# A change to a kernel

A Trainium2 kernel in raw Bass. Each change is traced through the code before it is run; then its result is given, and at the end why.

## The inputs

From the reference program:

~~~python
kernel_name = 'mk_xattn_ffn_d1_seqx_r8_f9c058'
~~~

The reference program's inputs, by name, type and shape:

~~~text
x: float32 [16, 56, 128]
ctx_1024: float32 [16, 1500, 128]
mask_BxSxS2_bf1: bool [16, 56, 1500]
L0_xattn_Wq: float32 [16, 128, 64]
L0_xattn_Wk: float32 [16, 128, 64]
L0_xattn_Wv: float32 [16, 128, 64]
L0_xattn_Wo: float32 [1024, 128]
L0_ffn_ln1_w: float32 [128]
L0_ffn_ln2_w: float32 [128]
L0_ffn_wq: float32 [128, 128]
L0_ffn_wk: float32 [128, 64]
L0_ffn_wv: float32 [128, 64]
L0_ffn_wo: float32 [128, 128]
L0_ffn_router_w: float32 [128, 8]
L0_ffn_w_gate: float32 [8, 128, 448]
L0_ffn_w_up: float32 [8, 128, 448]
L0_ffn_w_down: float32 [8, 448, 128]
~~~

## The kernel

This version passes the check below. Parts that the changes do not touch are left out, as marked.

~~~python
from contextlib import ExitStack
import concourse.bass as bass
from concourse import mybir
ALU = mybir.AluOpType
ACT = mybir.ActivationFunctionType
AX_X = mybir.AxisListType.X
F32 = mybir.dt.float32
F32R = mybir.dt.float32r
BF16 = mybir.dt.bfloat16
I32 = mybir.dt.int32
U8 = mybir.dt.uint8
B, SQ, D = 16, 56, 128
SK = 1500
H, DH = 16, 64
KT = 125
NT = SK // KT
HALF = H // 2 * SQ
COLS = H * SQ
HP = H // 2
KV = 8
SMALL = 12
HA, DA, E, M = 16, 8, 8, 448
DUOS, WIDE = E // 2, 2 * M
# ... lines 24 to 31 stand in the diff
AW = 2 * (2 * DA + 2)
EARLY = 4
SPLIT_AT = (3, 6, 9)
RMS_EPS = 1e-6
SCALE_A = float(1.0 / DA ** 0.5)
PAIRS = B // 2
ROW2 = 64
ROWS = ROW2 + SQ
CH = 500
NCH = SK // CH
# ... lines 42 to 45 left out
HEADS_FOLD = 4
TILES, TR = 7, 128
MAIN, REST = 2 * SQ, 8
TILES_OF = (4, 3)
CHUNKS = TILES * NCH
UNITS = 2 * NT
SLOTS = 11
NP = 4
# ... lines 54 to 63 left out
TURN_BANKS = (0, 5)
def xattn_ffn_kernel(nc: bass.Bass, t, out):
    ctx, cross, attention, folding = ExitStack(), ExitStack(), ExitStack(), ExitStack()
    with ctx:
        def kept(name, shape, dtype=F32):
            return ctx.enter_context(nc.sbuf_tensor(name, shape, dtype))
        def sb(name, shape, dtype=F32):
            return cross.enter_context(nc.sbuf_tensor(name, shape, dtype))
        def early(name, shape, dtype=F32):
            return folding.enter_context(nc.sbuf_tensor(name, shape, dtype))
        def own(name, shape, dtype=F32):
            return attention.enter_context(nc.sbuf_tensor(name, shape, dtype))
        def sem(name):
            return ctx.enter_context(nc.semaphore(name))
        x_rows = kept("x_rows", [128, PAIRS, D])
        ident = kept("ident", [128, 128])
        stats = kept("stats", [128, PAIRS, 6])
        moments = kept("moments", [128, PAIRS, 2])
        nrm = kept("nrm", [128, 4, PAIRS])
        attn_w = {n: kept(f"attn_{n}", [D, D]) for n in ("q", "q_turned", "k", "k_turned", "v", "o")}
        router = kept("router", [D, E])
        ln_w = kept("ln_w", [D, 2])
        cos_t, sin_t = kept("cos_t", [D, ROW2]), kept("sin_t", [D, ROW2])
        head_sel = kept("head_sel", [D, HA])
        v_sel = kept("v_sel", [2 * SQ, D])
# ... lines 89 to 110 left out
        o_pair = sb("o_pair", [D, H, 128])
        w_q = early("w_q", [2 * DH, 2, HEADS_FOLD, D])
        w_k = early("w_k", [2 * DH, 2, HEADS_FOLD, D])
        xn = early("xn", [128, PAIRS, D])
        folding.close()
        p_rows |= {s: sb(f"p_rows{s}", [TR, SK]) for s in (7, 8, 9, 10)}
        cross.close()
        z = kept("z", [128, PAIRS, D])
        zn = kept("zn", [128, PAIRS, D])
        hT = kept("hT", [D, PAIRS * 128])
# ... lines 121 to 127 stand in the diff
        causal_f = own("causal_f", [SQ, COLS])
        causal = own("causal", [SQ, COLS], BF16)
        ident_b = own("ident_b", [SQ, ROWS], BF16)
        v_heads = own("v_heads", [2 * SQ, B, HA // 2, 2 * DA + 2])
        k_heads = [own(f"k_heads{i}", [D, HA, SQ]) for i in range(4)]
        att_max = own("att_max", [128, PAIRS, HA])
        att_inv = own("att_inv", [128, PAIRS, HA])
        ao = [own(f"ao{i}", [128, D]) for i in range(2)]
        aoT = [own(f"aoT{i}", [D, ROWS]) for i in range(2)]
        att = [own(f"att{i}", [128, HA, SQ]) for i in range(3)]
        attT = [own(f"attT{i}", [2 * SQ, HA // 2, ROWS]) for i in range(2)]
        attention.close()
        h_hi, h_lo = kept("h_hi", [D, PAIRS * 128], F32R), kept("h_lo", [D, PAIRS * 128], F32R)
        gates = kept("gates", [128, PAIRS, E])
        gate_max, gate_sum = kept("gate_max", [128, PAIRS]), kept("gate_sum", [128, PAIRS])
        above, same = kept("above", [128, PAIRS, E, E]), kept("same", [128, PAIRS, E, E])
        rank = kept("rank", [128, PAIRS, E])
# ... lines 145 to 156 stand in the diff
        down_lo = [kept(f"down_lo{i}", [MT, NM, D], F32R) for i in range(2)]
        def bank(name):
            return ctx.enter_context(nc.psum_tensor(name, [128, 512], F32))
        scores = [bank(f"scores{i}") for i in range(2)]
        outT = [bank(f"outT{i}") for i in range(2)]
        pT = [bank(f"pT{i}") for i in range(2)]
        misc = [bank(f"misc{i}") for i in range(2)]
        bank = scores + outT + pT + misc
        s_x = sem("s_x")
        s_wqk, s_wvo, s_const = sem("s_wqk"), sem("s_wvo"), sem("s_const")
# ... lines 167 to 190 left out
        s_zn, s_hT, s_hT_sb = sem("s_zn"), sem("s_hT"), sem("s_hT_sb")
        s_qk, s_rope, s_v, s_v_sb = sem("s_qk"), sem("s_rope"), sem("s_v"), sem("s_v_sb")
        s_kh, s_att, s_att_sub, s_att_exp = sem("s_kh"), sem("s_att"), sem("s_att_sub"), sem("s_att_exp")
        s_attT, s_attT_sb, s_ao, s_ao_sb = sem("s_attT"), sem("s_attT_sb"), sem("s_ao"), sem("s_ao_sb")
        s_aoT, s_aoT_sb, s_wo, s_z = sem("s_aoT"), sem("s_aoT_sb"), sem("s_wo"), sem("s_z")
        s_zn2, s_h2, s_h_hi, s_h_lo = sem("s_zn2"), sem("s_h2"), sem("s_h_hi"), sem("s_h_lo")
        s_h2_sb = sem("s_h2_sb")
        s_logits, s_lmax, s_lexp, s_gates = sem("s_logits"), sem("s_lmax"), sem("s_lexp"), sem("s_gates")
        s_gT, s_gT_hi, s_gT_lo = sem("s_gT"), sem("s_gT_hi"), sem("s_gT_lo")
        s_up_raw, s_down_raw, s_sel = sem("s_up_raw"), sem("s_down_raw"), sem("s_sel")
# ... lines 201 to 214 stand in the diff
        def query_parts(tile, pair, k, two):
            g, folded = FOLD_ORDER[k], misc[k % 2][:, 0:HEADS_FOLD * ROWS].rearrange("p (h n) -> p h n", n=ROWS)
            rows = folded[:, :, ROW2 * two:ROW2 * two + SQ]
            whole = HEADS_FOLD if g < 3 else 2
            parts = [(tile[:, 2 * g:2 * g + whole // 2, 0:MAIN].rearrange("p t (h n) -> p t h n", h=2),
                      rows[:, 0:whole, :].rearrange("p (t h) n -> p t h n", h=2))]
            if g == 3:
                parts.append((tile[:, :, MAIN:TR].rearrange("p t (h n) -> p h t n", h=2),
                              rows[:, 2:4, :].rearrange("p h (t n) -> p h t n", n=REST)))
            return parts
        @block.sync
        def _(sp):
            sp.wait_ge(s_set, 1)
            for half in range(2):
                sp.dma_start(x_rows[ROW2 * half:ROW2 * half + SQ, :, :],
                             t["x"].rearrange("(t two) q d -> two q t d", two=2)[half]).then_inc(s_x, 16)
# ... lines 231 to 252 left out
            for k, name in enumerate(("wvT", "wo")):
# ... lines 254 to 271 left out
            for c, name in ((causal_f, "causal"), (rank_tri, "rank_tri"), (expert_sel_f, "expert_sel")):
                sp.dma_start(c[:], t[name]).then_inc(s_mixed, 16)
            for e in range(DUOS):
# ... lines 275 to 278 left out
            for c in range(2):
                sp.wait_ge(s_final, c + 1)
                for half in range(2):
                    sp.dma_start(out.rearrange("(t two) q d -> two q t d", two=2)[half][:, 4 * c:4 * c + 4],
                                 z[ROW2 * half:ROW2 * half + SQ, 4 * c:4 * c + 4, :]).then_inc(s_out, 16)
            sp.wait_ge(s_out, 64)
        @block.tensor
        def _(pe):
            banks = scores + outT
            def fold_weights(which, g):
                part, rows = g in (1, 2), slice(DH * (g >= 2), DH * (g >= 2) + DH)
                w1, w2 = (w_vo[:, 0], w_vo[:, 1]) if which else (w_q, w_k)
                if which:
# ... lines 292 to 296 left out
                o = misc[g % 2] if which else banks[g]
                for k in range(HEADS_FOLD):
                    mm = nc.tensor.matmul(o[:, k * D:(k + 1) * D], w1[rows, part, k, :], w2[rows, part, k, :],
                                          start=True, stop=True)
                mm.then_inc(s_fold, 1)
            def fold_queries(pair, k):
# ... lines 303 to 305 left out
                elif pair >= 2:
                    pe.wait_ge(s_y_add, pair - 1)
                for i in range(HEADS_FOLD):
                    mm = nc.tensor.matmul(misc[k % 2][:, i * ROWS:(i + 1) * ROWS], a_w[:, HEADS_FOLD * g + i, :],
                                          xnT[:, pair, 0:ROWS], start=True, stop=True)
                mm.then_inc(s_q, 1)
            def score(b, d):
                i, c, n = d // NCH, d % NCH, CHUNKS * b + d
                q, ks = b % 2, slice(c * CH, c * CH + CH)
# ... lines 315 to 324 left out
            def turn(b, u):
                half, j, n = u // NT, u % NT, UNITS * b + u
                if j == 0:
                    pe.wait_ge(s_p, TILES * b + (TILES_OF[0], TILES)[half])
                if n >= 2:
                    pe.wait_ge(s_p_lo, n - 1)
                for i in range(TILES_OF[half]):
                    slot = (TILES * b + TILES_OF[0] * half + i) % SLOTS
                    mm = nc.tensor.transpose(pT[n % 2][0:KT, i * TR:(i + 1) * TR], p_rows[slot][:, j * KT:(j + 1) * KT],
                                             ident[:])
                mm.then_inc(s_pT, 1)
            def weigh(n):
                b, u = n // UNITS, n % UNITS
                half, j, q, w = u // NT, u % NT, b % 2, n % NP
                vs, cols = slice(j * D, (j + 1) * D), TILES_OF[half] * TR
                o = outT[half][:, 0:cols]
                if u == 0:
                    pe.wait_ge(s_v_lo, 2 * (b + 1))
                if j == 0 and b:
                    pe.wait_ge(s_o, 2 * b - 1 + half)
# ... lines 345 to 348 left out
            def project(pair, k):
# ... lines 350 to 352 left out
                for h in range(HEADS_OUT * k, HEADS_OUT * (k + 1)):
                    mm = nc.tensor.matmul(misc[0][0:ROWS, 0:D], o_pair[:, h, 0:ROWS], b_w[:, h, :],
                                          start=(h == 0), stop=(h == H - 1))
                if k == len(PROJECT_AT) - 1:
                    mm.then_inc(s_y, 1)
            def step(b):
                last = b == B - 1
                for u in range(UNITS):
                    turn(b, u)
                    if u < CHUNKS and not last:
# ... lines 363 to 365 left out
                    if b == 0 and u in WEIGHTS_FOLD_AT:
                        fold_weights(1, WEIGHTS_FOLD_AT.index(u))
                    if b % 2 == 0 and b and u in PROJECT_AT:
                        project(b // 2 - 1, PROJECT_AT.index(u))
# ... lines 370 to 373 left out
                    if u == TURN_ROWS_AT and last:
                        turn_rows(0, s_zn, s_hT)
                    if u in QK_AT and last:
                        query_key(0, QK_AT.index(u))
            def turn_rows(c, done, sem_, at=None):
                for i in range(4 * c, 4 * c + 4):
                    pe.wait_ge(done, i + 1)
                    mm = nc.tensor.transpose(bank[TURN_BANKS[c] if at is None else at][:, i % 4 * 128:i % 4 * 128 + 128],
                                             zn[:, i, :], ident[:])
                mm.then_inc(sem_, 1)
            def query_key(c, k):
# ... lines 385 to 389 left out
                nc.tensor.matmul(bank[QK_BANKS[c][k]][:], attn_w[("k", "k_turned", "q", "q_turned")[k]][:],
# ... lines 391 to 394 left out
            for i in range(PAIRS):
                pe.wait_ge(s_xn, i + 1)
                mm = nc.tensor.transpose(pT[i // 4][:, (i % 4) * D:(i % 4) * D + D], xn[:, i, :], ident[:])
                if i % 4 == 3:
                    mm.then_inc(s_xT, 1)
# ... lines 400 to 409 left out
            def batch(tile, b):
                return tile[:, ROW2 * b:ROW2 * b + SQ]
            def values(c):
# ... lines 413 to 415 left out
                for b in range(8 * c, 8 * c + 8):
                    mm = nc.tensor.matmul(bank[6 + b // 4 % 2][0:2 * SQ, b % 4 * D:b % 4 * D + D],
                                          hT_twice[:, b, :], attn_w["v"][:], start=True, stop=True)
                    if b % 4 == 3:
                        mm.then_inc(s_v, 1)
            def attend(i):
# ... lines 422 to 426 left out
                for c in range(2):
                    nc.tensor.matmul(bank[2 * (i % 2) + c][0:ROWS, 0:HALF], ident_b[:],
                                     causal[:, c * HALF:(c + 1) * HALF], start=True, stop=False)
                for h in range(2):
                    b = 2 * i + h
                    pe.wait_ge(s_kh, b + 1)
                    for c in range(2):
                        mm = nc.tensor.matmul(bank[2 * (i % 2) + c][ROW2 * h:ROW2 * h + SQ, 0:HALF], batch(qT, b),
                                              k_heads[b % 4][:, HP * c:HP * (c + 1), :], start=False, stop=True)
                mm.then_inc(s_att, 1)
            def turn_attention(i):
# ... lines 438 to 440 left out
                for hp in range(HA // 2):
                    mm = nc.tensor.transpose(bank[4 + hp // 4][0:2 * SQ, hp % 4 * ROWS:hp % 4 * ROWS + ROWS],
                                             att[i % 3][0:ROWS, 2 * hp:2 * hp + 2, :], ident[0:ROWS, 0:ROWS])
                mm.then_inc(s_attT, 1)
            def weigh_values(i):
# ... lines 446 to 450 left out
                for hp in range(HA // 2):
                    mm = nc.tensor.matmul(bank[out_banks(i)[0]][0:ROWS, AW * hp:AW * (hp + 1)], attT[i % 2][:, hp, :],
                                          v_heads[:, 2 * i:2 * i + 2, hp, :], start=True, stop=True)
                mm.then_inc(s_ao, 1)
            def turn_output(i):
# ... lines 456 to 458 left out
                nc.tensor.transpose(bank[out_banks(i)[1]][:, 0:ROWS], ao[i % 2][0:ROWS, :], ident[0:ROWS, 0:ROWS]) \
                    .then_inc(s_aoT, 1)
            def project_output(i):
                pe.wait_ge(s_aoT_sb, i + 1)
                nc.tensor.matmul(bank[out_banks(i)[2]][0:ROWS, 128:256], aoT[i % 2][:], attn_w["o"][:],
# ... lines 464 to 469 left out
            for i in range(PAIRS + 1):
# ... lines 471 to 478 left out
                elif 1 < i < PAIRS:
# ... lines 480 to 491 left out
            for i in (PAIRS - 2, PAIRS - 1):
                project_output(i)
            for c in range(2):
                turn_rows(c, s_zn2, s_h2, 4 + c)
            for i in range(PAIRS):
                pe.wait_ge(s_h2_sb, i // 4 + 1)
                mm = nc.tensor.matmul(bank[6][0:ROWS, E * i:E * i + E], hT[:, 128 * i:128 * i + ROWS], router[:],
                                      start=True, stop=True)
            mm.then_inc(s_logits, 1)
# ... lines 501 to 514 stand in the diff
                if n % (2 * NM) == 0:
# ... lines 516 to 524 stand in the diff
                    nc.tensor.matmul(o, up_hi[e % 2][:, k, ms], columns(h_hi, half), start=True, stop=False)
                    nc.tensor.matmul(o, up_hi[e % 2][:, k, ms], columns(h_lo, half), start=False, stop=False)
                    nc.tensor.matmul(o, up_lo[e % 2][:, k, ms], columns(h_hi, half), start=False, stop=True) \
                        .then_inc(sem_, 1)
            def down(n):
# ... lines 530 to 544 stand in the diff
                mm.then_inc(s_moe, 1)
            hidden(0)
            hidden(1)
            pe.wait_ge(s_gates, 1)
            for i in range(PAIRS):
                mm = nc.tensor.transpose(bank[4 + i // 4][0:E, i % 4 * 128:i % 4 * 128 + ROWS], gates[0:ROWS, i, :],
                                         ident[0:ROWS, 0:ROWS])
                if i % 4 == 3:
                    mm.then_inc(s_gT, 1)
            hidden(2)
            spread_gates(0)
            hidden(3)
            for n in range(EARLY, STEPS + LAG_E):
                if EARLY <= n < STEPS:
                    hidden(n)
                if n >= LAG_E:
                    down(n - LAG_E)
                if n == STEPS + LAG_E - 2:
# ... lines 563 to 565 left out
        def _(act):
            banks = scores + outT
            def take_weights(which, g):
                act.wait_ge(s_fold, len(banks) + g + 1 if which else FOLD_ORDER.index(g) + 1)
                rows = slice(HEADS_FOLD * g, HEADS_FOLD * (g + 1))
                if which:
                    nc.scalar.copy(b_w[:, rows, :], misc[g % 2][:]).then_inc(s_folded, 1)
                else:
                    nc.scalar.activation(a_w[:, rows, :], banks[g][:], ACT.Copy, scale=-SCALE).then_inc(s_folded, 1)
            def split_keys(b, c):
                if c == 0:
                    act.wait_ge(s_raw_kT, 16 * (b + 1))
                ks = slice(c * KH, (c + 1) * KH)
                nc.scalar.copy(kT_hi[b % 2][:, ks], raw_kT[:, ks]).then_inc(s_kT_hi, 1)
            def split_values(b, c):
                if c == 0:
                    act.wait_ge(s_raw_v, 16 * (b + 1))
                vs = slice(c * VH, (c + 1) * VH)
                nc.scalar.copy(v_hi[b % 2][:, vs], raw_v[:, vs]).then_inc(s_v_hi, 1)
            def take_queries(pair, k):
                act.wait_ge(s_q, 4 * pair + k + 1)
                for two in range(2):
                    for part, (o, folded) in enumerate(query_parts(q_hi[two], pair, k, two)):
                        ins = nc.scalar.copy(o, folded)
# ... lines 590 to 596 left out
            def high_part(n):
# ... lines 598 to 601 left out
                nc.scalar.copy(p_hi[n % NP][:, 0:cols], pT[n % 2][0:KT, 0:cols]).then_inc(s_p_hi, 1)
            def take_output(b, half):
                act.wait_ge(s_pv, UNITS * b + NT * (half + 1))
                if b == 0 and half == 0:
                    act.wait_ge(s_o_set, 1)
                if b % 2 == 0 and b and half == 0:
                    act.wait_ge(s_y, b // 2)
                first, count, at = TILES_OF[0] * half, TILES_OF[half], ROW2 * (b % 2)
                rows = outT[half][:, 0:count * TR].rearrange("p (t n) -> p t n", n=TR)
                nc.scalar.copy(o_pair[:, 2 * first:2 * (first + count), at:at + SQ].rearrange("p (t h) n -> p t h n", h=2),
                               rows[:, :, 0:MAIN].rearrange("p t (h n) -> p t h n", h=2))
                nc.scalar.copy(o_pair[:, H - 2:H, at + REST * first:at + REST * (first + count)]
                               .rearrange("p h (t n) -> p t h n", n=REST),
                               rows[:, :, MAIN:TR].rearrange("p t (h n) -> p t h n", h=2)).then_inc(s_o, 1)
            def step(b):
                last = b == B - 1
                for u in range(UNITS):
# ... lines 619 to 621 left out
                    if b == 0 and u in WEIGHTS_FOLD_AT:
                        take_weights(1, WEIGHTS_FOLD_AT.index(u))
                    if u == NT + LAG:
                        take_output(b, 0)
                    if last:
# ... lines 627 to 637 left out
            for part, loaded in enumerate((s_wqk, s_wqk2)):
# ... lines 639 to 657 left out
            def twice(c):
                act.wait_ge(s_hT_sb, c + 1)
                for k in range(2):
                    nc.scalar.copy(hT_twice[:, 8 * c:8 * c + 8, SQ * k:SQ * k + SQ],
                                   hT[:, 512 * c:512 * c + 512].rearrange("p (b n) -> p b n", n=ROW2)[:, :, 0:SQ]) \
# ... lines 663 to 665 left out
            nc.scalar.copy(v_heads[:, :, :, 2 * DA:], v_sel[:].rearrange("p (h two d) -> p h two d", two=2, d=DA)[:, :, :, 0]
                           .unsqueeze(1).to_broadcast([2 * SQ, B, HA // 2, 2])).then_inc(s_v_ones, 1)
            act.wait_ge(s_mixed, 48)
            nc.scalar.copy(causal[:], causal_f[:]).then_inc(s_cast, 1)
            nc.scalar.copy(ident_b[:, 0:ROW2], ident[0:SQ, 0:ROW2]).then_inc(s_cast, 1)
            nc.scalar.copy(ident_b[:, ROW2:], ident[0:SQ, 0:SQ]).then_inc(s_cast, 1)
# ... lines 672 to 674 left out
            def take_attT(i):
# ... lines 676 to 678 left out
                for c in range(2):
                    nc.scalar.copy(attT[i % 2][:, 4 * c:4 * c + 4, :],
                                   bank[4 + c][0:2 * SQ, 0:4 * ROWS].rearrange("p (h n) -> p h n", h=4)) \
                        .then_inc(s_attT_sb, 1)
            def take_aoT(i):
# ... lines 684 to 686 left out
                nc.scalar.copy(aoT[i % 2][:], bank[out_banks(i)[1]][:, 0:ROWS]).then_inc(s_aoT_sb, 1)
            def split_expert(e, k):
                act.wait_ge((s_up_raw, s_up_raw, s_down_raw)[k], 16 * (e + 1))
                if e >= 2:
                    act.wait_ge(s_down if k == 2 else s_up, 2 * NM * (e - 1))
                if k < 2:
                    nc.scalar.copy(up_hi[e % 2][:, k, :], up_raw[:, k, :]).then_inc(s_w_hi, 1)
                else:
                    nc.scalar.copy(down_hi[e % 2][:], down_raw[:]).then_inc(s_w_hi, 1)
            for i in range(PAIRS + 3):
                if i == 1:
                    twice(1)
                if 3 <= i:
                    take_aoT(i - 3)
                if i < PAIRS:
                    exponentials_a(i)
                if 1 <= i <= PAIRS:
                    take_attT(i - 1)
                if i in WEIGHTS_AT:
                    split_expert(0, WEIGHTS_AT.index(i))
# ... lines 707 to 729 stand in the diff
                nc.scalar.copy(h_hi[:, 512 * c:512 * c + 512], hT[:, 512 * c:512 * c + 512]).then_inc(s_h_hi, 1)
            act.wait_ge(s_lmax, 1)
            nc.scalar.activation(gates[0:ROWS], gates[0:ROWS], ACT.Exp).then_inc(s_lexp, 1)
            silu_of(0)
            silu_of(1)
            act.wait_ge(s_gT_set, 1)
            for c in range(2):
                act.wait_ge(s_gT, c + 1)
                nc.scalar.copy(gateT[0:E, 512 * c:512 * c + 512].rearrange("p (b n) -> p b n", n=128)[:, :, 0:ROWS],
                               bank[4 + c][0:E, :].rearrange("p (b n) -> p b n", n=128)[:, :, 0:ROWS]).then_inc(s_gT_hi, 1)
            silu_of(2)
            silu_of(3)
# ... lines 742 to 756 stand in the diff
            chained = [0]
            def then(ins, *more):
                for x in (ins, *more):
                    chained[0] += 1
                    x.then_inc(s_step, 1)
                dve.wait_ge(s_step, chained[0])
            def rsqrt_seed(v, y, a):
                vi, yi, ai = (w.bitcast(I32) for w in (v, y, a))
                then(nc.vector.tensor_scalar(ai, vi, 1, None, ALU.logical_shift_right))
                then(nc.vector.tensor_scalar(yi, ai, -1, RSQRT_SEED, ALU.mult, ALU.add))
            def newton(v, y, a):
                then(nc.vector.scalar_tensor_tensor(out=a, in0=y, scalar=-0.5, in1=y, op0=ALU.mult, op1=ALU.mult))
                then(nc.vector.tensor_tensor(a, a, v, ALU.mult))
                then(nc.vector.scalar_tensor_tensor(out=y, in0=a, scalar=1.5, in1=y, op0=ALU.add, op1=ALU.mult))
# ... lines 771 to 774 left out
            def variances(first, end):
                then(*[nc.vector.bn_aggr(moments[:, i, :], stats[:, i, :]) for i in range(first, end)])
                then(nc.vector.tensor_scalar(nrm[:, 0, first:end], moments[:, first:end, 1], LN_EPS, None, ALU.add))
# ... lines 778 to 781 left out
            for i in range(PAIRS):
                nc.vector.tensor_scalar(xn[:, i, :], x_rows[:, i, :], moments[:, i, 0:1], nrm[:, 1, i:i + 1],
                                        ALU.subtract, ALU.mult).then_inc(s_xn, 1)
            for half in range(2):
                dve.wait_ge(s_xT, half + 1)
                nc.vector.tensor_copy(xnT[:, 4 * half:4 * half + 4, :], pT[half][:]).then_inc(s_xT_used, 1)
            def split_first_keys(b, c):
                dve.wait_ge(s_kT_hi, 2 * b + c + 1)
                ks = slice(c * KH, (c + 1) * KH)
# ... lines 791 to 801 left out
            def mask_scores(b, d):
# ... lines 803 to 812 left out
                nc.vector.tensor_tensor_reduce(out=p_rows[n % SLOTS][:, c * CH:(c + 1) * CH], in0=scores[g % 2][0:TR, 0:CH],
                                               in1=bias_rows[n % MASKS][:, c * CH:(c + 1) * CH], scale=1.0, scalar=BIG / 2,
                                               op0=ALU.add, op1=ALU.min, accum_out=min_part[:, n, c:c + 1]) \
# ... lines 816 to 829 left out
            def add_output(pair):
                dve.wait_ge(s_y, pair + 1)
                rows = x_rows[0:ROWS, pair, :]
                nc.vector.tensor_tensor(rows, misc[0][0:ROWS, 0:D], rows, ALU.add).then_inc(s_y_add, 1)
            mean_sq, inv_rms = nrm[:, 2, :], nrm[:, 3, :]
            def layernorm(first, end):
                then(*[nc.vector.tensor_scalar(z[:, i, :], x_rows[:, i, :], moments[:, i, 0:1], nrm[:, 1, i:i + 1],
                                               ALU.subtract, ALU.mult) for i in range(first, end)])
            def squares(first, end):
                for i in range(first, end):
                    nc.vector.tensor_tensor_reduce(out=zn[:, i, :], in0=z[:, i, :], in1=z[:, i, :], scale=1.0,
                                                   scalar=0.0, op0=ALU.mult, op1=ALU.add,
                                                   accum_out=nrm[:, 2, i:i + 1]).then_inc(s_square, 1)
            def mean_squares(first, end):
                then(nc.vector.tensor_scalar(mean_sq[:, first:end], mean_sq[:, first:end], 1.0 / D, RMS_EPS,
                                             ALU.mult, ALU.add))
            def rmsnorm(first, end, sem_):
                for i in range(first, end):
                    nc.vector.tensor_scalar(zn[:, i, :], z[:, i, :], nrm[:, 3, i:i + 1], None, ALU.mult).then_inc(sem_, 1)
            def take_turned(which, c, done, sem_, at=None):
                dve.wait_ge(done, c + 1)
                nc.vector.tensor_scalar(hT[:, 512 * c:512 * c + 512], bank[TURN_BANKS[c] if at is None else at][:], ln_w[:, which:which + 1], None,
                                        ALU.mult).then_inc(sem_, 1)
            def rotate(c, k):
                dst, at = (kT, qT)[k], 6 * c + 3 * k
                dve.wait_ge(s_qk, 4 * c + 2 * k + 2)
                for j, (o, table) in enumerate(((turn_a, cos_t), (turn_b, sin_t))):
                    if at:
                        dve.wait_ge(s_rope, at)
                    nc.vector.tensor_tensor(o[:].rearrange("p (b n) -> p b n", n=ROW2),
                                            bank[QK_BANKS[c][2 * k + j]][:].rearrange("p (b n) -> p b n", n=ROW2),
                                            table[:].unsqueeze(1).to_broadcast([D, 8, ROW2]), ALU.mult) \
                        .then_inc(s_rope, 1)
                dve.wait_ge(s_rope, at + 2)
                nc.vector.tensor_tensor(dst[:, 512 * c:512 * c + 512], turn_a[:], turn_b[:], ALU.add).then_inc(s_rope, 1)
            def norms_step(u):
# ... lines 866 to 893 left out
                if u in (QK_AT[2], QK_AT[3] + 1):
                    rotate(0, (QK_AT[2], QK_AT[3] + 1).index(u))
            def step(b):
                last = b == B - 1
                for u in range(UNITS):
                    low_part(UNITS * b + u)
                    if u < CHUNKS and not last:
# ... lines 901 to 903 left out
                    if last:
# ... lines 905 to 927 left out
            def place_values(c):
                for g in (2 * c, 2 * c + 1):
                    dve.wait_ge(s_v, g + 1)
                    nc.vector.tensor_tensor(
                        v_heads[:, 4 * g:4 * g + 4, :, 0:2 * DA],
                        bank[6 + g % 2][0:2 * SQ, :].rearrange("p (b h n) -> p b h n", b=4, n=2 * DA),
                        v_sel[:].rearrange("p (h n) -> p h n", n=2 * DA).unsqueeze(1)
                        .to_broadcast([2 * SQ, 4, HA // 2, 2 * DA]), ALU.mult) \
# ... lines 936 to 951 left out
            def subtract_max(i):
                dve.wait_ge(s_att, i + 1)
                s_ = [bank[2 * (i % 2) + c][0:ROWS, 0:HALF].rearrange("p (h n) -> p h n", h=HP) for c in range(2)]
# ... lines 955 to 963 left out
            def take_ao(i):
# ... lines 965 to 967 left out
                own = [bank[out_banks(i)[0]][ROW2 * h:ROW2 * h + SQ, 0:AW * HA // 2]
                       .rearrange("p (h b n) -> p h b n", b=2, n=2 * DA + 2)[:, :, h, :] for h in range(2)]
                inv_ = [att_inv[ROW2 * h:ROW2 * h + SQ, i, :].rearrange("p (h two) -> p h two", two=2) for h in range(2)]
                then(*[nc.vector.reciprocal(inv_[h], own[h][:, :, 2 * DA:]) for h in range(2)])
                for h in range(2):
                    ins = nc.vector.tensor_tensor(
                        ao[i % 2][ROW2 * h:ROW2 * h + SQ, :].rearrange("p (h two d) -> p h two d", two=2, d=DA),
                        own[h][:, :, 0:2 * DA].rearrange("p h (two d) -> p h two d", d=DA),
                        inv_[h].unsqueeze(3).to_broadcast([SQ, HA // 2, 2, DA]), ALU.mult)
                ins.then_inc(s_ao_sb, 1)
            def add_attention(i):
                dve.wait_ge(s_wo, i + 1)
                nc.vector.tensor_tensor(z[0:ROWS, i, :], bank[out_banks(i)[2]][0:ROWS, 128:256], z[0:ROWS, i, :], ALU.add) \
# ... lines 981 to 1000 left out
            def split_expert(e, k):
# ... lines 1002 to 1005 left out
                else:
                    nc.vector.tensor_tensor(down_lo[e % 2][:], down_raw[:], down_hi[e % 2][:],
                                            ALU.subtract).then_inc(s_w_lo, 1)
            dve.wait_ge(s_logits, 1)
            logits = bank[6][0:ROWS, 0:PAIRS * E].rearrange("p (t e) -> p t e", e=E)
            R = [ROWS, PAIRS, E]
# ... lines 1012 to 1016 left out
            R4 = [ROWS, PAIRS, E, E]
# ... lines 1018 to 1021 left out
            then(nc.vector.tensor_tensor(same[0:ROWS], same[0:ROWS],
                                         rank_tri[0:ROWS].unsqueeze(1).to_broadcast(R4), ALU.mult))
            then(nc.vector.tensor_tensor(above[0:ROWS], above[0:ROWS], same[0:ROWS], ALU.add))
            then(nc.vector.tensor_reduce(rank[0:ROWS], above[0:ROWS], AX_X, ALU.add))
            then(nc.vector.scalar_tensor_tensor(out=rank[0:ROWS], in0=rank[0:ROWS], scalar=1.5, in1=gates[0:ROWS],
                                                op0=ALU.is_lt, op1=ALU.mult))
            then(nc.vector.tensor_reduce(gate_sum[0:ROWS], rank[0:ROWS], AX_X, ALU.add))
            then(nc.vector.reciprocal(gate_sum[0:ROWS], gate_sum[0:ROWS]))
            nc.vector.tensor_tensor(gates[0:ROWS], rank[0:ROWS], gate_sum[0:ROWS].unsqueeze(2).to_broadcast(R),
                                    ALU.mult).then_inc(s_gates, 1)
            def activate(n):
# ... lines 1033 to 1041 stand in the diff
                dve.wait_ge(s_gT_hi, c + 1)
                cols = slice(512 * c, 512 * c + 512)
                pick = lambda w: w.rearrange("p (b n) -> p b n", n=128)[:, :, 0:ROWS]
                nc.vector.tensor_tensor(pick(gateT[LOW:LOW + E, cols]), pick(bank[4 + c][0:E, :]), pick(gateT[0:E, cols]),
                                        ALU.subtract).then_inc(s_gT_lo, 1)
            activate(2)
            activate(3)
# ... lines 1049 to 1064 stand in the diff
                rows = z[0:ROWS, 4 * c:4 * c + 4, :]
                nc.vector.tensor_tensor(rows, bank[7 - c][0:ROWS, :].rearrange("p (t n) -> p t n", n=D), rows, ALU.add) \
                    .then_inc(s_final, 1)
        @block.gpsimd
        def _(pool):
            def split_values(b, c):
                pool.wait_ge(s_v_hi, 2 * b + c + 1)
                vs = slice(c * VH, (c + 1) * VH)
                nc.gpsimd.tensor_tensor(v_lo[b % 2][:, vs], raw_v[:, vs], v_hi[b % 2][:, vs], ALU.subtract) \
                    .then_inc(s_v_lo, 1)
            def split_keys(b, c):
                pool.wait_ge(s_kT_hi, 2 * b + c + 1)
                ks = slice(c * KH, (c + 1) * KH)
                nc.gpsimd.tensor_tensor(kT_lo[b % 2][:, ks], raw_kT[:, ks], kT_hi[b % 2][:, ks], ALU.subtract) \
                    .then_inc(s_kT_lo, 1)
            def mask_bias(n):
# ... lines 1081 to 1083 left out
                nc.gpsimd.tensor_scalar(bias_rows[n % MASKS][:], raw_mask[n % RAW_MASKS][:], -BIG, BIG, ALU.mult, ALU.add) \
                    .then_inc(s_bias, 1)
            def normalise(n):
                pool.wait_ge(s_inv, n + 1)
                p = p_rows[n % SLOTS]
                nc.gpsimd.tensor_scalar(p[:], p[:], inv[:, n:n + 1], 1.0, ALU.mult, ALU.mult).then_inc(s_p, 1)
            def step(b):
                for u in range(UNITS):
# ... lines 1092 to 1098 left out
                    if b == 0 and u == WEIGHTS_FOLD_AT[-1] + 2:
                        pool.wait_ge(s_folded, 2 * len(scores + outT))
                        nc.gpsimd.memset(o_pair[:, :, SQ:ROW2], 0.0).then_inc(s_o_set, 1)
# ... lines 1102 to 1110 left out
            for i in range(TILES):
# ... lines 1112 to 1115 left out
                elif i == TILES - 3:
# ... lines 1117 to 1120 left out
            for b in range(B):
# ... lines 1122 to 1125 left out
                nc.gpsimd.tensor_tensor(k_heads[b % 4][:],
                                        kT[:, ROW2 * b:ROW2 * b + SQ].unsqueeze(1).to_broadcast([D, HA, SQ]),
                                        head_sel[:].unsqueeze(2).to_broadcast([D, HA, SQ]), ALU.mult).then_inc(s_kh, 1)
            for k in range(3):
                pool.wait_ge(s_w_hi, k + 1)
                low, raw, high = ((up_lo[0][:, k, :], up_raw[:, k, :], up_hi[0][:, k, :]) if k < 2 else
                                  (down_lo[0][:], down_raw[:], down_hi[0][:]))
                nc.gpsimd.tensor_tensor(low, raw, high, ALU.subtract).then_inc(s_w_lo_first, 1)
            pool.wait_ge(s_zn2, PAIRS)
            nc.gpsimd.memset(gateT[:].bitcast(F32), 0.0).then_inc(s_gT_set, 1)
# ... lines 1136 to 1139 left out
            nc.gpsimd.memset(moeT[:], 0.0).then_inc(s_moe_set, 1)
            for n in range(STEPS):
                pool.wait_ge(s_act_hi, n + 1)
                if n >= NA:
                    pool.wait_ge(s_down, n - NA + 1)
                nc.gpsimd.tensor_tensor(act_lo[n % NA][:], act_f[n % NA][:], act_hi[n % NA][:], ALU.subtract) \
                    .then_inc(s_act_lo, 1)
def _constants():
    import numpy as np
    place = np.arange(ROW2, dtype=np.float32)[:, None]
    freq = (np.float32(1.0) / np.float32(10000.0) ** (np.arange(0, DA, 2, dtype=np.float32) / np.float32(DA)))
    angle = (place * freq[None, :].astype(np.float32)).astype(np.float32)
    cos = np.tile(np.cos(angle), (1, 2 * HA)).T
    sin = np.tile(np.concatenate([-np.sin(angle), np.sin(angle)], axis=1), (1, HA)).T
# ... lines 1154 to 1162 stand in the diff
            "head_sel": np.repeat(np.eye(HA, dtype=np.float32), DA, axis=0), "expert_sel": high_and_low,
            "rank_tri": np.broadcast_to(np.tril(np.ones((E, E), np.float32), -1), (128, E, E)).copy(),
            "ident": np.eye(128, dtype=np.float32)}
def kernel(x, ctx_1024, mask_BxSxS2_bf1, L0_xattn_Wq, L0_xattn_Wk, L0_xattn_Wv, L0_xattn_Wo, L0_ffn_ln1_w,
           L0_ffn_ln2_w, L0_ffn_wq, L0_ffn_wk, L0_ffn_wv, L0_ffn_wo, L0_ffn_router_w, L0_ffn_w_gate, L0_ffn_w_up,
           L0_ffn_w_down):
    import numpy as np
    import concourse.bacc as bacc
    from concourse.bass_utils import run_bass_kernel_spmd
    c = np.ascontiguousarray
    ctx = np.asarray(ctx_1024)
    wk = np.asarray(L0_ffn_wk)
    rows = np.concatenate([np.tile(np.arange(SQ), (TILES, 2)),
                           np.tile(np.arange(SQ).reshape(TILES, REST), (1, 2))], axis=1)
    def by_groups(w):
        w = w.reshape(DH, H // HEADS_FOLD, HEADS_FOLD, D)
        return c(np.concatenate([w[:, [0, 1]], w[:, [3, 2]]], axis=0))
    turned = np.arange(D) // DA * DA + (np.arange(D) + DA // 2) % DA
    arrays = {
# ... lines 1182 to 1184 left out
        "mask": c(c(mask_BxSxS2_bf1).view(np.uint8)[:, rows]).reshape(B * TILES, TR, SK),
        "wqT": by_groups(np.asarray(L0_xattn_Wq).transpose(2, 0, 1)),
        "wkT": by_groups(np.asarray(L0_xattn_Wk).transpose(2, 0, 1)),
        "wvT": by_groups(np.asarray(L0_xattn_Wv).transpose(2, 0, 1)),
        "wo": by_groups(np.asarray(L0_xattn_Wo).reshape(H, DH, D).transpose(1, 0, 2)),
        "attn_q": c(L0_ffn_wq),
        "attn_q_turned": c(np.asarray(L0_ffn_wq)[:, turned]),
        "attn_k": c(np.repeat(wk.reshape(D, KV, DA), HA // KV, axis=1).reshape(D, D)),
        "attn_k_turned": c(np.repeat(wk.reshape(D, KV, DA), HA // KV, axis=1).reshape(D, D)[:, turned]),
        "attn_v": c(np.repeat(np.asarray(L0_ffn_wv).reshape(D, KV, DA), HA // KV, axis=1).reshape(D, D)),
        "attn_o": c(L0_ffn_wo),
        "router": c(L0_ffn_router_w),
        "ln_w": c(np.stack([np.asarray(L0_ffn_ln1_w), np.asarray(L0_ffn_ln2_w)], axis=1)),
        "w_up": c(np.stack([np.asarray(w).reshape(DUOS, 2, D, M).transpose(0, 2, 1, 3).reshape(DUOS, D, WIDE)
                            for w in (L0_ffn_w_gate, L0_ffn_w_up)], axis=2)),
        "w_down": c(np.asarray(L0_ffn_w_down).reshape(DUOS, NM, MT, D).transpose(0, 2, 1, 3)),
# ... lines 1201 to 1203 left out
    t = {n: nc.dram_tensor(f"in_{n}", a.shape, mybir.dt.from_np(a.dtype), kind="ExternalInput").ap()
# ... lines 1205 to 1209 left out
~~~

## The check

Each version is built for the chip and then run in the instruction-level simulator with its race detector on. The run must end, and the outputs must be finite and agree with the reference within bounds. A version can fail by a data race, a semaphore race, a deadlock, NaN or inf, wrong values, a read of memory that it has not written, or a refusal by the build. The simulator fills memory that was never written with NaN and refuses most reads of bytes that still belong to an earlier tile.

## Change 1, to the kernel above

~~~diff
--- before.py
+++ after.py
@@ -24,8 +24,8 @@
 MT = 128
 NM = WIDE // MT
 STEPS = DUOS * 2 * NM
-SPREAD_AT = (0, M // MT, M // MT + 1)
-SPREADS = len(SPREAD_AT)
+MIDDLE, MH = M // MT, M % MT
+SPREAD_AT = (1, MIDDLE + 1)
 LOW = 32
 WEIGHTS_AT = (4, 5, 6)
 NA, LAG_E = 5, 4
@@ -121,7 +121,7 @@
         rank_tri = kept("rank_tri", [128, E, E])
         up_raw = kept("up_raw", [D, 2, WIDE])
         down_raw = kept("down_raw", [MT, NM, D])
-        expert_sel_f = kept("expert_sel_f", [128, DUOS, SPREADS, MT])
+        expert_sel_f = kept("expert_sel_f", [128, E, MT])
         hT_twice = own("hT_twice", [D, B, 2 * SQ])
         turn_a, turn_b = own("turn_a", [D, 512]), own("turn_b", [D, 512])
         qT, kT = own("qT", [D, PAIRS * 128]), own("kT", [D, PAIRS * 128])
@@ -145,12 +145,12 @@
         gateT = kept("gateT", [128, PAIRS * 128], F32R)
         gate_cols = [kept(f"gate_cols{i}", [MT, HALF]) for i in range(2)]
         silu = [kept(f"silu{i}", [MT, HALF]) for i in range(NA)]
-        act_raw = [kept(f"act_raw{i}", [MT, HALF]) for i in range(NA)]
+        gated = kept("gated", [D, HALF])
         act_f = [kept(f"act_f{i}", [MT, HALF]) for i in range(NA)]
         act_hi = [kept(f"act_hi{i}", [MT, HALF], F32R) for i in range(NA)]
         act_lo = [kept(f"act_lo{i}", [MT, HALF], F32R) for i in range(NA)]
         moeT = kept("moeT", [D, PAIRS * 128])
-        expert_sel = kept("expert_sel", [128, DUOS, SPREADS, MT], F32R)
+        expert_sel = kept("expert_sel", [128, E, MT], F32R)
         up_hi = [kept(f"up_hi{i}", [D, 2, WIDE], F32R) for i in range(2)]
         up_lo = [kept(f"up_lo{i}", [D, 2, WIDE], F32R) for i in range(2)]
         down_hi = [kept(f"down_hi{i}", [MT, NM, D], F32R) for i in range(2)]
@@ -201,14 +201,13 @@
         s_w_hi, s_w_lo, s_w_lo_first = sem("s_w_hi"), sem("s_w_lo"), sem("s_w_lo_first")
         s_gc, s_gc_sb = sem("s_gc"), sem("s_gc_sb")
         s_gate, s_up, s_silu = sem("s_gate"), sem("s_up"), sem("s_silu")
-        s_act_raw, s_actf = sem("s_act_raw"), sem("s_actf")
+        s_actf = sem("s_actf")
+        s_gated, s_sum = sem("s_gated"), sem("s_sum")
         s_act_hi, s_act_lo, s_down = sem("s_act_hi"), sem("s_act_lo"), sem("s_down")
         s_moe_set, s_gT_set = sem("s_moe_set"), sem("s_gT_set")
         s_moeT, s_moe, s_res, s_final = sem("s_moeT"), sem("s_moe"), sem("s_res"), sem("s_final")
         def out_banks(i):
             return (6, 7, 7) if i < PAIRS - 1 else (0, 2, 3)
-        def spread_of(n):
-            return n // NM * SPREADS + sum(n % NM >= m for m in SPREAD_AT) - 1
         def low_parts(e, k):
             return (s_w_lo_first, k) if e == 0 else (s_w_lo, 3 * (e - 1) + k)
         block = ctx.enter_context(nc.Block())
@@ -501,14 +500,13 @@
             def columns(tile, half):
                 return tile[:, half * 512:half * 512 + 512].rearrange("p (b n) -> p b n", n=ROW2)[:, :, 0:SQ]
             def spread_gates(w):
-                e, half = w // (2 * SPREADS), w // SPREADS % 2
+                half, x = w // 2 % 2, w // 4 * 2 + w % 2
                 pe.wait_ge(s_gT_lo, 2)
                 pe.wait_ge(s_sel, 1)
                 if w >= 2:
                     pe.wait_ge(s_gc_sb, w - 1)
-                o = bank[6 + w % 2][0:MT, 0:HALF]
-                nc.tensor.matmul(o, expert_sel[:, e, w % SPREADS, :], columns(gateT, half), start=True, stop=True) \
-                    .then_inc(s_gc, 1)
+                nc.tensor.matmul(bank[6 + w % 2][0:MT, 0:HALF], expert_sel[:, x, :], columns(gateT, half),
+                                 start=True, stop=True).then_inc(s_gc, 1)
             def hidden(n):
                 e, half, m = n // (2 * NM), n // NM % 2, n % NM
                 ms = slice(MT * m, MT * m + MT)
@@ -516,9 +514,9 @@
                     pe.wait_ge(*low_parts(e, 2))
                 if n in (0, NM):
                     pe.wait_ge(s_h_lo, half + 1)
-                if m in SPREAD_AT and n:
-                    spread_gates(spread_of(n))
-                for k, (sem_, used) in enumerate(((s_gate, s_silu), (s_up, s_act_raw))):
+                if m in SPREAD_AT and n > SPREAD_AT[0]:
+                    spread_gates(n // NM * 2 + SPREAD_AT.index(m))
+                for k, (sem_, used) in enumerate(((s_gate, s_silu), (s_up, s_actf))):
                     if n >= 2:
                         pe.wait_ge(used, n - 1)
                     o = bank[2 * k + n % 2][0:MT, 0:HALF]
@@ -530,15 +528,24 @@
                 e, half, m = n // (2 * NM), n // NM % 2, n % NM
                 pe.wait_ge(*low_parts(e, 3))
                 pe.wait_ge(s_act_lo, n + 1)
-                o = bank[4 + half][:, 0:HALF]
-                first, last = e == 0 and m == 0, e == DUOS - 1 and m == NM - 1
-                nc.tensor.matmul(o, down_hi[e % 2][:, m, :], act_hi[n % NA][:], start=first, stop=False)
-                nc.tensor.matmul(o, down_hi[e % 2][:, m, :], act_lo[n % NA][:], start=False, stop=False)
-                nc.tensor.matmul(o, down_lo[e % 2][:, m, :], act_hi[n % NA][:], start=False, stop=last) \
-                    .then_inc(s_down, 1)
+                parts = []
+                if m <= MIDDLE:
+                    parts.append((0, slice(0, MT if m < MIDDLE else MH)))
+                if m >= MIDDLE:
+                    parts.append((1, slice(MH if m == MIDDLE else 0, MT)))
+                for which, rows in parts:
+                    w = n // NM * 2 + which
+                    first, last = m == (0, MIDDLE)[which], m == (MIDDLE, NM - 1)[which]
+                    if first and w >= 2:
+                        pe.wait_ge(s_gated, w - 1)
+                    o = bank[4 + which][:, 0:HALF]
+                    nc.tensor.matmul(o, down_hi[e % 2][rows, m, :], act_hi[n % NA][rows, :], start=first, stop=False)
+                    nc.tensor.matmul(o, down_hi[e % 2][rows, m, :], act_lo[n % NA][rows, :], start=False, stop=False)
+                    mm = nc.tensor.matmul(o, down_lo[e % 2][rows, m, :], act_hi[n % NA][rows, :], start=False, stop=last)
+                mm.then_inc(s_down, 1)
             def turn_back(c):
                 pe.wait_ge(s_moeT, c + 1)
-                pe.wait_ge(s_gc_sb, DUOS * 2 * SPREADS)
+                pe.wait_ge(s_gc_sb, 2 * E)
                 for k in range(4):
                     mm = nc.tensor.transpose(bank[7 - c][0:ROWS, D * k:D * (k + 1)],
                                              moeT[:, 128 * (4 * c + k):128 * (4 * c + k) + ROWS], ident[:])
@@ -707,23 +714,18 @@
             def take_gates(w):
                 act.wait_ge(s_gc, w + 1)
                 if w >= 2:
-                    act.wait_ge(s_actf, NM * ((w - 1) // SPREADS) + SPREAD_AT[(w - 1) % SPREADS])
+                    act.wait_ge(s_gated, w - 1)
                 nc.scalar.copy(gate_cols[w % 2][:], bank[6 + w % 2][0:MT, 0:HALF]).then_inc(s_gc_sb, 1)
             def silu_of(n):
                 act.wait_ge(s_gate, n + 1)
                 if n >= NA:
-                    act.wait_ge(s_act_raw, n - NA + 1)
+                    act.wait_ge(s_actf, n - NA + 1)
                 nc.scalar.activation(silu[n % NA][:], bank[n % 2][0:MT, 0:HALF], ACT.Silu).then_inc(s_silu, 1)
             def high(n):
                 act.wait_ge(s_actf, n + 1)
                 if n >= NA:
                     act.wait_ge(s_down, n - NA + 1)
                 nc.scalar.copy(act_hi[n % NA][:], act_f[n % NA][:]).then_inc(s_act_hi, 1)
-            def take_sum(c):
-                act.wait_ge(s_moe_set, 1)
-                act.wait_ge(s_down, STEPS - (1 - c) * NM)
-                nc.scalar.copy(moeT[:, 512 * c:512 * c + 512].rearrange("p (b n) -> p b n", n=ROW2)[:, :, 0:SQ],
-                               bank[4 + c][:, 0:HALF].rearrange("p (b n) -> p b n", n=SQ)).then_inc(s_moeT, 1)
             nc.scalar.copy(expert_sel[:], expert_sel_f[:]).then_inc(s_sel, 1)
             for c in range(2):
                 act.wait_ge(s_h2_sb, c + 1)
@@ -742,15 +744,13 @@
             for n in range(STEPS + 1):
                 if n < STEPS:
                     if n % NM in SPREAD_AT:
-                        take_gates(spread_of(n))
+                        take_gates(n // NM * 2 + SPREAD_AT.index(n % NM))
                     if n >= EARLY:
                         silu_of(n)
                 if n >= 1:
                     high(n - 1)
                 if n % (2 * NM) in SPLIT_AT and n // (2 * NM) < DUOS - 1:
                     split_expert(n // (2 * NM) + 1, SPLIT_AT.index(n % (2 * NM)))
-            for c in range(2):
-                take_sum(c)
         @block.vector
         def _(dve):
             nc.vector.memset(x_rows[:], 0.0).then_inc(s_set, 1)
@@ -1033,9 +1033,29 @@
                 dve.wait_ge(s_up, n + 1)
                 dve.wait_ge(s_silu, n + 1)
                 if n >= NA:
-                    dve.wait_ge(s_actf, n - NA + 1)
-                nc.vector.tensor_tensor(act_raw[n % NA][:], bank[2 + n % 2][0:MT, 0:HALF], silu[n % NA][:], ALU.mult) \
-                    .then_inc(s_act_raw, 1)
+                    dve.wait_ge(s_act_lo, n - NA + 1)
+                nc.vector.tensor_tensor(act_f[n % NA][:], bank[2 + n % 2][0:MT, 0:HALF], silu[n % NA][:], ALU.mult) \
+                    .then_inc(s_actf, 1)
+            def gate_expert(w):
+                half, n = w // 2 % 2, w // 2 * NM + (MIDDLE, NM - 1)[w % 2]
+                total = moeT[:, 512 * half:512 * half + 512].rearrange("p (b n) -> p b n", n=ROW2)[:, :, 0:SQ]
+                own = bank[4 + w % 2][:, 0:HALF].rearrange("p (b n) -> p b n", n=SQ)
+                gate = gate_cols[w % 2][:].rearrange("p (b n) -> p b n", n=SQ)
+                dve.wait_ge(s_down, n + 1)
+                dve.wait_ge(s_gc_sb, w + 1)
+                if w in (0, 2):
+                    dve.wait_ge(s_moe_set, 1)
+                    nc.vector.tensor_tensor(total, own, gate, ALU.mult).then_inc(s_gated, 1)
+                else:
+                    if w == 2 * E - 2:
+                        dve.wait_ge(s_moeT, 1)
+                    elif w >= 3:
+                        dve.wait_ge(s_sum, w - (3 if w == 2 * E - 1 else 2))
+                    nc.vector.tensor_tensor(gated[:].rearrange("p (b n) -> p b n", n=SQ), own, gate, ALU.mult).then_inc(s_gated, 1)
+                dve.wait_ge(s_gated, w + 1)
+                if w not in (0, 2):
+                    nc.vector.tensor_tensor(total, total, gated[:].rearrange("p (b n) -> p b n", n=SQ), ALU.add) \
+                        .then_inc(s_moeT if w // 4 == DUOS - 1 and w % 2 else s_sum, 1)
             activate(0)
             activate(1)
             for c in range(2):
@@ -1049,16 +1069,16 @@
             for n in range(STEPS):
                 if n >= EARLY:
                     activate(n)
-                dve.wait_ge(s_act_raw, n + 1)
-                dve.wait_ge(s_gc_sb, spread_of(n) + 1)
-                if n >= NA:
-                    dve.wait_ge(s_act_lo, n - NA + 1)
-                nc.vector.tensor_tensor(act_f[n % NA][:], act_raw[n % NA][:], gate_cols[spread_of(n) % 2][:], ALU.mult) \
-                    .then_inc(s_actf, 1)
+                d = n - LAG_E - 1
+                if d >= 0 and d % NM in (MIDDLE, NM - 1):
+                    gate_expert(d // NM * 2 + (d % NM > MIDDLE))
                 if n % (2 * NM) in SPLIT_AT and n // (2 * NM) < DUOS - 1:
                     split_expert(n // (2 * NM) + 1, SPLIT_AT.index(n % (2 * NM)))
                 if n == 2 * NM:
                     nc.vector.tensor_tensor(z[0:ROWS], z[0:ROWS], x_rows[0:ROWS], ALU.add).then_inc(s_res, 1)
+            for d in range(STEPS - LAG_E - 1, STEPS):
+                if d % NM in (MIDDLE, NM - 1):
+                    gate_expert(d // NM * 2 + (d % NM > MIDDLE))
             dve.wait_ge(s_res, 1)
             for c in range(2):
                 dve.wait_ge(s_moe, c + 1)
@@ -1154,9 +1174,8 @@
     causal = np.where(np.arange(SQ)[None, :] > np.arange(SQ)[:, None], np.float32(-BIG), np.float32(0.0))
     v_sel = np.zeros((2, SQ, HA // 2, 2, DA), np.float32)
     v_sel[0, :, :, 0], v_sel[1, :, :, 1] = 1.0, 1.0
-    whose = np.arange(DUOS)[:, None, None] * 2 + (np.array(SPREAD_AT)[:, None] * MT + np.arange(MT)) // M
-    expert_sel = (np.arange(E)[:, None, None, None] == whose).astype(np.float32)
-    high_and_low = np.zeros((128,) + expert_sel.shape[1:], np.float32)
+    expert_sel = np.broadcast_to(np.eye(E, dtype=np.float32)[:, :, None], (E, E, MT))
+    high_and_low = np.zeros((128, E, MT), np.float32)
     high_and_low[0:E] = high_and_low[LOW:LOW + E] = expert_sel
     return {"cos": cos.astype(np.float32), "sin": sin.astype(np.float32),
             "causal": np.tile(causal, (1, HA)).astype(np.float32), "v_sel": v_sel.reshape(2 * SQ, D),
~~~

### Trace

1. The diff in order.
- Constants: `MIDDLE, MH = M // MT, M % MT`, `SPREAD_AT = (1, MIDDLE + 1)`; `SPREADS` goes.
- `expert_sel_f` and `expert_sel` become `[128, E, MT]`. `act_raw` (5 slots) goes and `gated [D, HALF]` comes.
- Semaphores: `s_act_raw` goes, `s_gated` and `s_sum` come; `spread_of` goes.
- PE: `spread_gates(w)` indexes by half and expert (banks 6, 7). `hidden` calls it at m = 1 and 4, and its up banks wait on `s_actf`. `down` splits tile 3 by rows into banks 4 and 5. `turn_back` waits for `2 * E`.
- ACT: `take_gates` waits on `s_gated`; `silu_of` waits on `s_actf`; `take_sum` goes.
- DVE: `activate` writes `act_f` directly. The new `gate_expert(w)` reads banks 4/5 and `gate_cols`, and writes `gated` and `moeT`. The loop calls it at a lag of `LAG_E + 1`, plus a tail.
- Host: `expert_sel` becomes an identity repeated over MT.

2. Constants. M = 448, WIDE = 896, MT = 128, so NM = 7, DUOS = 4, STEPS = 56. MIDDLE = 3, MH = 64, SPREAD_AT = (1, 4), HALF = 448, NA = 5, LAG_E = 4, EARLY = 4. The first expert of a duo owns rows 0..447: tiles 0, 1, 2 and rows 0..63 of tile 3. The second owns rows 64..127 of tile 3 and tiles 4..6. This matches `parts`.

3. Constant tables. `high_and_low` is (128, 8, 128), equal to the new `expert_sel_f`. Rows 0..7 and 32..39 hold the identity, matching the high and low rows of `gateT`. Each selector costs 8·128·4 = 4096 bytes against 4·3·128·4 = 6144 before. `act_raw` frees 5·1792 bytes and `gated` takes 1792. Space shrinks.

4. Index w. With `n // NM * 2 + index`, w = 4·duo + 2·half + which. `half = w // 2 % 2` and `x = w // 4 * 2 + w % 2` recover the half and the expert. On PE w = 0 is issued explicitly after `hidden(2)`; n = 1 is excluded by `n > SPREAD_AT[0]`. Then n = 4 gives 1, n = 8 gives 2, n = 11 gives 3, and n = 53 gives 15. That makes 16 = 2·E spreads, which agrees with `turn_back`.

5. Split matmuls. At m = 3, is rows 64:128 a legal contraction slice? Both operands start at partition 64 with K = 64, one of the starts 0/32/64/96 that the Trainium skill's tensor engine page allows. The two parts write different banks, 4 and 5. The first part of each group has `start=True` and the last has `stop=True`: for which = 0, m = 0 and m = 3; for which = 1, m = 3 and m = 6. Bank 4 held the turned gates; `spread_gates(0)` waits `s_gT_lo` 2 before any `down`, and that increment follows the DVE reads, which themselves waited on the ACT reads through `s_gT_hi`. It closes.

6. `act_f` reuse. `activate(5)` waits `s_act_lo` 1. The pool subtract for step 0 came after `s_act_hi` 1, so ACT's read of `act_f[0]` and the pool's read are both over. `silu[0]` is rewritten by `silu_of(5)` after `s_actf` 1, which follows its reader. Up bank `2 + n % 2` is refilled after `s_actf` n-1, the read of step n-2. These close.

7. `gate_cols` reuse is the next place. ACT runs, for each n:
`if n % NM in SPREAD_AT: take_gates(n // NM * 2 + ...)`, then `if n >= EARLY: silu_of(n)`, then `high(n - 1)`.
First trips: n = 1 gives `take_gates(0)` with no reuse wait. n = 4 gives `take_gates(1)`, then `silu_of(4)`. n = 5, 6, 7 give `silu_of(5..7)`. With `silu_of(0..3)` issued before the loop, `s_silu` reaches 8.
At n = 8, 8 % 7 = 1, so `take_gates(2)` runs first. It does `act.wait_ge(s_gated, w - 1)`, that is `s_gated` at least 1, ahead of `silu_of(8)`.

8. Who raises `s_gated` to 1? Only `gate_expert(0)` on DVE. The DVE loop is:
`if n >= EARLY: activate(n)`, then `d = n - LAG_E - 1`, then `if d >= 0 and d % NM in (MIDDLE, NM - 1): gate_expert(...)`.
n = 5, 6, 7 give d = 0, 1, 2, none of which is 3 or 6. n = 8 gives d = 3, so `gate_expert(0)` is called in that trip, after `activate(8)`.

9. Can `activate(8)` finish without ACT? It contains `dve.wait_ge(s_silu, n + 1)`, that is `s_silu` at least 9. Step 7 left `s_silu` at 8. The ninth increment is that of `silu_of(8)`, which sits on ACT behind the wait of `take_gates(2)`. So ACT waits for `s_gated` 1, held by DVE behind its wait for `s_silu` 9, held by ACT. Each wait sits on its own engine's in-order stream, so neither stream can step past it. The cycle is complete.

10. Could another increment break it? In the printed code `s_gated` is incremented only inside `gate_expert`, in both branches, and `s_silu` only in `silu_of`. The DVE tail calls come after the whole loop. PE offers no way out: `down(3)` is issued at n = 7 after `hidden(7)` and can supply `s_down` 4, but that is the wait inside `gate_expert(0)`, which is never reached. The same shape returns at n = 11: `take_gates(3)` needs `s_gated` 2, while `gate_expert(1)` (d = 6) follows `activate(11)`.

11. Does anything else stop the run before n = 8? For `high(3)`, the ACT trip n = 4 waits `s_actf` 4, given by `activate(3)`. For trips 5 to 7, `high(n - 1)` waits on `activate(n - 1)`, whose silu was issued in the trip before. PE needs `s_actf` n-1 for its up bank: `hidden(8)` waits 7, which is available. Nothing stops there.

12. Remaining places. `gate_expert(w)` for w = 0 and 2 writes the two halves of `moeT` directly after `s_moe_set`; w = 1 and w >= 3 use `gated` and add. Each product has one PSUM input (`own`) and one SBUF input. `dve.wait_ge(s_gated, w + 1)` orders the product before the add. On `s_sum`, w = 1 gives 1, w = 3 gives 2, w = 4 gives 3 and w = 12 gives 11; w = 13 goes to `s_moeT` 1, w = 14 to `s_sum` 12 and w = 15 to `s_moeT` 2. w = 14 waits `s_moeT` 1, and w = 15 waits `s_sum` 12. The waits protect `gated` consistently.

13. Weighing. The data layout, counts and bank use of the new scheme hold together. The one fault is the order around n = 8. ACT asks for the expert's gating before it issues the silu that DVE must consume before it performs that gating. It is certain on every schedule and comes before any output, so the forecast is a deadlock.

Verdict before the run: it deadlocks (chance of passing: 3 in 100).

### Result

The version failed with a data race.

~~~text
RaceCondition: Single-core race (core 0)
WRITE(up_hi0) without proper synchronization with prior op WRITE(attT1) which is Activation instruction #738, but this WRITE is only synchronized with Activation instructions through #735.
Prior Instruction I-8462 : ACT TensorCopy wait:S[s_ao]>=2 out=[dt.float32@attT1_set:[[960, 112], [1, 480]]] in=[dt.float32@pT0_set:[[512, 112], [1, 480]]]  update:S[s_attT_sb]++1
Current Instruction I-8465 : ACT TensorCopy wait:S[s_up_raw]>=16 out=[dt.float32r@up_hi0_set:[[1792, 128], [1, 896]]] in=[dt.float32@up_raw_set:[[1792, 128], [1, 896]]]  update:S[s_w_hi]++1
  Fi
~~~

## Trying a fix

At likely trip i = 4, the ACT write of `up_hi0` (wait `s_up_raw` 16) hits bytes of `attT1`, whose copy is #738; ACT is synchronised only through #735. The message is cut after that. From the region's base, `attT1` spans about bytes 66240 to 70080. `up_hi0` started at 75584. Replacing `act_raw` by `gated` removes 7168 bytes and the smaller `expert_sel` 2048, so it starts at 66368. A repair must keep duo 0's early weights above the region. Allocating `up_hi1` first places it there instead; it is written only after the attention. A wait would delay the weights instead. Steps 7 to 10 hold too: `take_gates(2)` blocks the `silu_of(8)` that DVE needs before `gate_expert(0)`. The silu must go first.

~~~diff
--- before.py
+++ after.py
@@ -152,5 +152,5 @@
         moeT = kept("moeT", [D, PAIRS * 128])
         expert_sel = kept("expert_sel", [128, E, MT], F32R)
-        up_hi = [kept(f"up_hi{i}", [D, 2, WIDE], F32R) for i in range(2)]
+        up_hi = [kept(f"up_hi{i}", [D, 2, WIDE], F32R) for i in (1, 0)][::-1]
         up_lo = [kept(f"up_lo{i}", [D, 2, WIDE], F32R) for i in range(2)]
         down_hi = [kept(f"down_hi{i}", [MT, NM, D], F32R) for i in range(2)]
@@ -744,8 +744,8 @@
             for n in range(STEPS + 1):
                 if n < STEPS:
+                    if n >= EARLY:
+                        silu_of(n)
                     if n % NM in SPREAD_AT:
                         take_gates(n // NM * 2 + SPREAD_AT.index(n % NM))
-                    if n >= EARLY:
-                        silu_of(n)
                 if n >= 1:
                     high(n - 1)
~~~

`up_hi0` now starts near 73536, and the other weight tiles lie higher, all above 70080. The total is unchanged. With `silu_of(8)` first, `activate(8)` ends, `gate_expert(0)` finds `down(3)` from trip 7, and `take_gates(2)` gets its count; trips 11, 15 and 18 repeat this. The risk is a shifted late tile, such as `moeT` or `expert_sel`, over attention bytes whose last use rests on left-out waits, or the half-row matmuls. The printed waits seem enough, so passing is more likely than not. Chance of passing: 80 in 100.

The patched version passed the check.

The passing run confirms that placing `up_hi1` first and issuing the silu before `take_gates` together clear the check. Neither hunk ran alone, so the deadlock was never seen in a run; the patched version was not run on a chip. The patch cures the fault, keeps the whole change and adds no wait. It gives up only the early place of `take_gates` in ACT's trip. The try's sentence that the other weight tiles lie higher leaves out `up_hi1`: it now starts near 66368, over `attT1`, and is safe only because its write comes after the attention. The placement remains unenforced: later shrinking could bring the overlap back.

## Why change 1 failed

The rule, from the message: two overlapping writes by Activation instructions need synchronization, even though both are on one engine. Before the change no printed wait ordered the writes of these two tiles; only a gap of about 5.5 KB beyond `attT1` did.

A chip would be harmed (not run): the skill gives ACT a strict FIFO, yet `take_attT(5)` and `take_attT(7)` later write `attT[1]` over the high weights, and nothing printed restores them.

The trace in hindsight. Step 3 missed the fault. Its counts are true, but it closed with "Space shrinks" and never asked where the later tiles land, although the printed `attention.close()`, the order of the `kept` lines and `WEIGHTS_AT = (4, 5, 6)` show that `up_hi0` is written while attention still runs.

Step 11 looked only at trips of the expert loop, so it missed the attention phase. Step 13 called the deadlock the one fault. That is false: the race is a second fault, and it is met first.

The cycle of steps 7 to 10 does follow from the code, but the failing run stopped before that point.

To carry over. When a change adds, removes, resizes or reorders tiles in a closed scope whose addresses are reused, or after it, recompute the offset of every later tile written before the old scope's work ends, and see that each overlap is ordered. A smaller total can create an overlap.
